# A change to a kernel

A Trainium2 kernel in raw Bass. Each change is traced through the code before it is run; then its result is given, and at the end why.

## The kernel

This version passes the check below. Parts that the changes do not touch are left out, as marked.

~~~python
from contextlib import ExitStack
import numpy as np
import concourse.bass as bass
from concourse import mybir
ALU = mybir.AluOpType
ACT = mybir.ActivationFunctionType
AX = mybir.AxisListType
F32 = mybir.dt.float32
F32R = mybir.dt.float32r
BF16 = mybir.dt.bfloat16
I32 = mybir.dt.int32
B, S, D = 8, 256, 128
TILES = B * S // 128
UNITS = 4
NCTX, DCTX = 512, 96
NLAYERS = 12
# ... lines 17 to 20 left out
RES = float(1.0 / np.sqrt(2.0))
BIG = 3.0e38
COLS = {
    "k": [("ident", 128), ("mhalf", 1), ("one", 1), ("m_q8", 1), ("m_k8", 1),
# ... lines 25 to 27 left out
    "f0": [("up", 4096), ("down", 4096), ("cent", 64), ("eb", 64), ("sup", 64), ("sdown", 128)],
    "a1": [("q", 512), ("k", 512), ("v", 128), ("o", 128), ("bo", 128)],
    "x1": [("q", 128), ("k", 128), ("v", 128), ("o", 128), ("bo", 128), ("bq", 1)],
    "f1": [("wg", 384), ("wu", 384), ("wd", 352)],
    "a2": [("q", 1024), ("k", 1024), ("v", 1024), ("o", 1024), ("bo", 128)],
# ... lines 33 to 39 stand in the diff
    "f3": [("w", 128), ("scale", 128), ("bias", 128)],
}
WIDTH = {name: sum(n for _, n in parts) for name, parts in COLS.items()}
def column(blob, key):
    at = 0
    for name, n in COLS[blob]:
        if name == key:
            return at, n
        at += n
    raise KeyError(key)
class Signal:
    __slots__ = ("queue", "place", "t", "value", "used")
    def __init__(self, queue, place, t, value=None):
        self.queue, self.place, self.t, self.value, self.used = queue, place, t, value, False
class Queue:
# ... lines 55 to 58 left out
    def push(self, op):
# ... lines 60 to 64 left out
        self.items.append((op.issue, op.after, sig))
        return sig
    def number(self):
        n = 0
        for _, _, sig in self.items:
# ... lines 70 to 73 left out
        seen = {}
        for issue, after, sig in self.items:
# ... lines 76 to 88 left out
class Op:
    __slots__ = ("queue", "issue", "after", "cost", "arrival")
    def __init__(self, queue, issue, after, cost, arrival=None):
        self.queue, self.issue, self.cost, self.arrival = queue, issue, cost, arrival
        self.after = tuple(s for s in after if s is not None)
# ... lines 94 to 96 left out
class Slot:
    def __init__(self, ap, r=None):
        self.ap, self.r, self.free, self.owner, self.heap = ap, r, (), None, None
    def release(self, *sigs):
        self.free, self.owner = tuple(s for s in sigs if s is not None), None
        if self.heap is not None:
            self.heap.back(self)
    def since(self):
        return max([0.0] + [x.t for x in self.free])
    def __getitem__(self, key):
        return self.ap[key]
class Store:
    def __init__(self, slots, keep=0):
        self.slots, self.keep = slots, keep
    def pick(self, chain, first):
        idle = [s for s in self.slots if s.owner is None]
        if not idle:
            return None
        if not first and sum(s.owner is not None and s.owner not in chain for s in self.slots) + self.keep >= len(self.slots):
            return None
        return min(idle, key=lambda s: s.since())
    def taken(self, slot):
        pass
class Heap:
    def __init__(self, cells, width, keep, view):
        self.cells, self.width, self.keep, self.view = [()] * cells, width, keep, view
    def pick(self, n, chain, first):
# ... lines 124 to 134 left out
        at = best[1]
        free = {x: None for c in self.cells[at:at + n] for x in c}
        slot = self.view(at * self.width, n * self.width)
        slot.free, slot.heap, slot.cells = tuple(free), self, (at, n)
        return slot
    def taken(self, slot):
        at, n = slot.cells
        self.cells[at:at + n] = [None] * n
    def back(self, slot):
        at, n = slot.cells
# ... lines 145 to 152 left out
class Banks:
    def __init__(self, heap, n, holds=None):
        self.heap, self.n, self.holds = heap, n, holds
    def pick(self, chain, first):
        if self.holds is not None and not first and sum(s.owner is not None for s in self.holds) >= 2:
            return None
        cells = self.heap.cells
        free = [i for i in range(0, len(cells), self.n) if all(cells[i + j] is not None for j in range(self.n))]
# ... lines 161 to 165 left out
        at = min(free, key=lambda i: (whole(i) and since(i) < first + 2000.0, since(i)))
        slot = self.heap.view(at * self.heap.width, self.n * self.heap.width)
        slot.free = tuple({x: None for j in range(self.n) for x in cells[at + j]})
# ... lines 169 to 174 left out
class Par:
    def __init__(self, *gens):
        self.gens = gens
# ... lines 178 to 180 left out
class Flag:
    def __init__(self):
        self.value = None
class Task:
    def __init__(self, gen, rank, parent=None, place=0):
        self.gen, self.rank, self.parent, self.place = gen, rank, parent, place
        self.root = parent.root if parent is not None else self
        self.want, self.left, self.results = None, 0, None
def weave(streams):
# ... lines 190 to 224 left out
    while tasks:
        options = []
        awake = [t for t in tasks if not isinstance(t.want, Flag) or t.want.value is not None]
        if not any(t.root is senior for t in awake):
# ... lines 229 to 250 left out
        _, task, what = min((o for o in options if o[0] <= first + 60.0), key=lambda o: (o[1].rank, o[0]))
# ... lines 252 to 266 left out
class Core:
    def __init__(self, nc, ctx, prefix):
        self.nc, self.ctx, self.prefix = nc, ctx, prefix
        names = ("pe", "act", "dve", "pool", "sp")
        qs = [Queue(ctx.enter_context(nc.semaphore(prefix + n)), {}) for n in names]
# ... lines 272 to 277 left out
    def line(self, name):
        return Line(self.ctx.enter_context(self.nc.semaphore(self.prefix + name)))
    def load(self, line, out, src, after=()):
        line.count += 16
        value = line.count
        n = size(out)
        def arrival(t):
            return Signal(line, None, t + 2000.0 + n * 128 * 4 / 180.0, value)
        return Op(self.sp, lambda e: e.dma_start(out, src).then_inc(line.sem, 16), after, 60.0, arrival)
    def mm(self, out, lhsT, rhs, start=True, stop=True, after=(), share=1):
        n = size(rhs) / 2.4 / share
        cost = 2 * max(107.0 / share, 2 * n) if lhsT.dtype == F32 else max(54.0, n)
        return Op(self.pe, lambda e: e.matmul(out, lhsT, rhs, start=start, stop=stop), after, cost)
    def tr(self, out, in_, after=()):
        n = in_.shape[0]
        ident = self.ident[0:n, 0:n]
        return Op(self.pe, lambda e: e.transpose(out, in_, ident), (self.constants,) + tuple(after), 107.0)
    def fn(self, out, in_, func=ACT.Copy, scale=1.0, bias=None, accum=None, after=()):
        ptrs = (not isinstance(scale, float)) + (bias is not None) + (accum is not None)
        cost = 70.0 + size(out) * 0.833 + 93.0 * ptrs
        kw = {} if accum is None else {"accum_out": accum}
        if bias is not None:
            kw["bias"] = bias
        return Op(self.act, lambda e: e.activation(out, in_, func, scale=scale, **kw), after, cost)
    def ts(self, out, in0, s1, op0, s2=None, op1=None, after=()):
        cost = 125.0 + size(out) * 1.04
        def issue(e):
            if op1 is None:
                return e.tensor_scalar(out, in0, s1, None, op0)
            return e.tensor_scalar(out, in0, s1, s2, op0, op1)
        return Op(self.dve, issue, after, cost)
    def tt(self, out, in0, in1, op, after=()):
        return Op(self.dve, lambda e: e.tensor_tensor(out, in0, in1, op), after, 70.0 + size(out) * 1.04)
    def stt(self, out, in0, scalar, in1, op0, op1, after=()):
        return Op(self.dve, lambda e: e.scalar_tensor_tensor(out, in0, scalar, in1, op0, op1), after,
                  70.0 + size(out) * 1.04)
    def copy(self, out, in_, after=()):
        return Op(self.dve, lambda e: e.tensor_copy(out, in_), after, 90.0 + size(out) * 1.04)
    def red(self, out, in_, op, negate=False, absolute=False, after=()):
        kw = {}
        if negate:
            kw["negate"] = True
        if absolute:
            kw["apply_absolute_value"] = True
        return Op(self.dve, lambda e: e.tensor_reduce(out, in_, AX.X, op, **kw), after, 70.0 + size(in_) * 1.04)
    def dv(self, call, cost, after=()):
        return Op(self.dve, call, after, cost)
    def scan(self, out, d0, d1, op0, op1, after=()):
        return self.dv(lambda e: e.tensor_tensor_scan(out, d0, d1, 0.0, op0, op1), 70.0 + size(out) * 2.08, after)
    def recip(self, out, in_, after=()):
        return self.dv(lambda e: e.reciprocal(out, in_), 70.0 + size(out) * 8.3, after)
    def zero(self, out, after=()):
        return self.dv(lambda e: e.memset(out, 0.0), 70.0 + size(out) * 0.52, after)
    def ones(self, out, n, after=()):
        return Op(self.pool, lambda e: e.memset(out, 1.0), after, 100.0 + n)
    def p_ts(self, out, in0, s1, op0, s2, op1, after=()):
        return Op(self.pool, lambda e: e.tensor_scalar(out, in0, s1, s2, op0, op1), after, 140.0 + size(out) * 1.05)
    def p_tt(self, out, in0, in1, op, after=()):
        return Op(self.pool, lambda e: e.tensor_tensor(out, in0, in1, op), after, 100.0 + size(out) * 2.1)
    def p_rsqrt(self, out, in_, after=()):
        e = self.mhalf.to_broadcast(list(out.shape))
        return Op(self.pool, lambda p: p.tensor_tensor(out, in_, e, ALU.pow), (self.constants,) + tuple(after), 230.0 + size(out) * 165.0)
    def either(self, out, in0, in1, op, after=()):
        return Either(self.tt(out, in0, in1, op, after), self.p_tt(out, in0, in1, op, after))
    def evac(self, out, in_, after=()):
        return Either(self.fn(out, in_, after=after), self.copy(out, in_, after=after))
class Net(Core):
    def __init__(self, nc, ctx, blobs, x, ctxT, ctxR, idx, out, first=None):
# ... lines 346 to 348 left out
        self.x_in, self.ctxT_in, self.ctxR_in, self.idx_in, self.out = x, ctxT, ctxR, idx, out
        self.base = (nc.sbuf_base + 63) // 64 * 64
        self.end = self.base
        a = self.arena
        self.X = a("X", 4 * TILES * D)[0].rearrange("p (t d) -> p t d", d=D)
        mats = WIDTH["a1"] + WIDTH["x1"]
        self.areas = {"A": a("wA", 4 * WIDTH["f0"]), "K": a("wK", 4 * WIDTH["k"]),
                      "B": a("wB", 4 * max(WIDTH["a0"] + WIDTH["x0"], WIDTH["x2"] + WIDTH["f2"])),
                      "C": a("wC", 4 * max(mats + 1088, WIDTH["a3"]))}
        self.where = {"k": ("K", 0), "a0": ("B", 0), "x0": ("B", WIDTH["a0"]), "f0": ("A", 0), "a1": ("C", 0),
                      "x1": ("C", WIDTH["a1"]), "a2": ("A", 0), "x2": ("B", 0), "f2": ("B", WIDTH["x2"]), "a3": ("C", 0),
                      "x3": ("B", 0), "f3": ("B", WIDTH["x3"])}
        self.lines = {}
        self.ident = self.w("k", "ident")
        self.mhalf = self.w("k", "mhalf")
        self.sel = a("sel", 4096)[1]
# ... lines 365 to 376 stand in the diff
        self.any_nan, self.count = a("any_nan", 4)[0], a("count", 4)[0]
        self.here = [Flag() for _ in range(UNITS)]
        self.out_line = self.line("out_line")
        self.mixed = first.mixed if first else nc.dram_tensor("mixed", (B, 16, 8, 16, 16), F32).ap()
        store = lambda name, n, cols, keep: Store([Slot(*a(f"{name}{i}", 4 * cols)) for i in range(n)], keep)
# ... lines 382 to 384 left out
        for i, s in enumerate(self.ctx_s.slots):
            s.line = self.line(f"ctx_line{i}")
        cells = (nc.sbuf_usable_end - self.end) // 1024
        start, views = self.end, {}
        def view(at, n):
            if (at, n) not in views:
                views[at, n] = [nc.alloc_sbuf_tensor_at(f"{self.prefix}heap{at}_{n}{e}", [128, n], dt, offset=start + 4 * at)
                                for e, dt in (("", F32), ("_r", F32R))]
            f, r = views[at, n]
            return Slot(f[:, :], r[:, :])
        self.heap = Heap(cells, 256, KEEP, view)
        self.quart, self.mid, self.va, self.half, self.big = (Room(self.heap, n) for n in (256, 512, 576, 1024, 2048))
        self.res, self.out8 = self.mid, self.big
        places = lambda n: Store([Slot(None) for _ in range(n)], 1)
        self.unit_leave, self.batch_leave, self.head_leave = places(N_UNIT), places(N_BATCH), places(N_HEAD)
        self.psum = first.psum if first else ctx.enter_context(nc.psum_tensor("psum", [128, 4096], F32))
        banks = Heap(8, 512, 0, lambda at, n: Slot(self.psum[:, at:at + n]))
        self.single, self.pair, self.held = Banks(banks, 1), Banks(banks, 2), Banks(banks, 1, [])
        self.xsig = [None] * UNITS
        self.even = [None] * UNITS
        self.ready = {blob: Flag() for blob in COLS}
        self.checked = Flag()
        self.done = {blob: [Flag() for _ in range(UNITS)] for blob in COLS}
    def finish(self, blob, u, sig):
        self.xsig[u] = sig
        self.done[blob][u].value = sig
# ... lines 411 to 417 left out
    def w(self, blob, key):
        area, at = self.where[blob]
        c, n = column(blob, key)
        return self.areas[area][0][:, at + c:at + c + n]
    def fetch(self, blob, after=()):
        area, at = self.where[blob]
        line = self.line("w_" + blob)
# ... lines 425 to 433 left out
def ln_stats(k, src, after):
    n = len(src)
    st = yield k.small
    s = yield [k.dv(lambda e, i=i: e.bn_stats(st[:, 6 * i:6 * i + 6], src[i]), 200.0, (after,) + st.free)
               for i in range(n)]
    s = yield [k.dv(lambda e, i=i: e.bn_aggr(st[:, 24 + 2 * i:26 + 2 * i], st[:, 6 * i:6 * i + 6]), 100.0, (s,))
               for i in range(n)]
    st.stat = s
    s = yield k.ts(st[:, 32:32 + n], st[:, 25:24 + 2 * n:2], 1e-5, ALU.add, after=(s,))
    s = yield k.p_rsqrt(st[:, 36:36 + n], st[:, 32:32 + n], after=(s,))
    return st, s
def transposed(k, tiles, after, store=None):
# ... lines 446 to 454 left out
    st, s = yield from ln_stats(k, src, k.xsig[u])
# ... lines 456 to 461 left out
def bc(ap, shape):
    return ap.to_broadcast(shape)
def mixer0(k, u):
    W = lambda key: k.w("a0", key)
    wsig = yield k.ready["a0"]
    src = k.unit(u)
    xl, sx, st = yield from normed(k, u)
# ... lines 469 to 472 left out
    xs = yield k.mid
# ... lines 474 to 519 left out
    s2 = yield k.zero(head[:, :], after=head.free)
# ... lines 521 to 531 left out
    s2 = yield k.copy(P8, pre[:, 63:512:64], after=(sacc,) + ch.free)
    s2 = yield k.zero(ch[:, 0:8:4], after=(s2,))
# ... lines 534 to 557 left out
    h2, s2, _ = yield from transposed(k, tiles_of(kt), (s,))
# ... lines 559 to 579 left out
def heads8(k, blob, u, b, g, xT, xs, va, vsig, osb, nkt, cx, cs, scale, biased):
    W = lambda key: k.w(blob, key)
    K = lambda key: k.w("k", key)
    wsig = yield k.ready[blob]
    nk = 128 * nkt
    half = 256 * (b % 2)
# ... lines 586 to 591 left out
        key = "v" if blob == "x3" else "k"
# ... lines 593 to 658 left out
    st = yield [k.tr(p[:, 128 * qt:128 * qt + 128], mt[:, 128 * qt:128 * qt + 128], after=(s,) + p.free)
                for qt in range(2)]
    mt.release(st)
    s2 = yield k.tt(q2.r, p[:, 0:256], qs.r, ALU.add, after=(st,) + q2.free)
# ... lines 663 to 683 left out
    for _ in range(2):
        pt = yield k.big
        pts.append((pt, [None, None]))
    sm = yield k.small
# ... lines 688 to 722 left out
def batch8(k, blob, u, b, xT, xs, xb, xbs, nkt, scale, biased):
    W = lambda key: k.w(blob, key)
    wsig = yield k.ready[blob]
    cx = cs = None
    half = 256 * (b % 2)
# ... lines 728 to 739 left out
    one = yield k.ones(va[:, 8:144 * nkt:9], 16 * nkt, va.free)
# ... lines 741 to 751 left out
    on = yield k.quart
    for qt in range(2):
# ... lines 754 to 761 left out
        p4 = p.ap.rearrange("p (n c) -> p n c", c=32)
# ... lines 763 to 770 left out
    oT, s, s2 = yield from transposed(k, tiles_of(on, 2), (s,))
    on.release(s2)
    if blob == "x3":
        line = k.line(f"mix{b}")
# ... lines 775 to 778 left out
def evenly(k, b, va, vsig):
    W = lambda key: k.w("x0", key)
    even, _ = k.even[b // 2]
# ... lines 782 to 791 left out
    half = 128 * (b % 2)
    s = yield k.copy(even[:, half:half + 128], p[:, 256:384], after=(s,) + even.free)
    p.release(s)
def project_out(k, b, lhs, wo, s, wsig, xb, xbs, buf):
# ... lines 796 to 798 left out
    half = 256 * (b % 2)
# ... lines 800 to 803 left out
def attn8(k, blob, u, nkt, scale, biased):
    wsig = yield k.ready[blob]
    xl, s, st = yield from normed(k, u)
    st.release(s)
    xT, xs, s2 = yield from transposed(k, tiles_of(xl), (s,), k.res)
# ... lines 809 to 819 left out
    k.finish(blob, u, max(r, key=lambda s: s.place))
def check0(k):
    yield Rank(1, UNITS)
    after = yield from gone(k, "x0")
    ok = yield k.mid
    sm = yield k.small
    scale = 8 ** -0.5
# ... lines 827 to 842 left out
    k.checked.value = s
# ... lines 844 to 857 left out
def moe0(k, u):
    W = lambda key: k.w("f0", key)
    K = lambda key: k.w("k", key)
    wsig = yield k.ready["f0"]
    xl, s, st = yield from normed(k, u)
    st.release(s)
    xT, xs, s2 = yield from transposed(k, tiles_of(xl), (s,), k.res)
# ... lines 865 to 913 left out
    for i in range(33):
# ... lines 915 to 923 left out
        else:
            s = yield k.mm(p[:, 0:512], W("up")[:, 128 * i:128 * i + 128], xT[:, :], after=(xs, wsig) + p.free)
            rows = slice(32 * (i // 8), 32 * (i // 8) + 32)
# ... lines 927 to 947 left out
def batch128(k, blob, u, b, xT, xs, xb, xbs, scale):
    W = lambda key: k.w(blob, key)
    wsig = yield k.ready[blob]
    half = 256 * (b % 2)
# ... lines 952 to 973 left out
    sm = yield k.small
# ... lines 975 to 985 left out
    PT = yield k.half
    p4 = PT.ap.rearrange("p (n q) -> p n q", q=256)
# ... lines 988 to 990 left out
        s2 = yield [k.tr(p[:, 128 * n:128 * n + 128], P[:, 512 * t + 128 * n:512 * t + 128 * n + 128],
                         after=(s,) + p.free) for n in range(4)]
# ... lines 993 to 1015 left out
def normed_context(k, b):
    cx = yield k.ctx_s
    raw = yield k.mid
    line = cx.line
# ... lines 1020 to 1022 left out
    st, s = yield from ln_stats(k, src, s)
# ... lines 1024 to 1029 left out
    s2 = yield k.dv(lambda e: e.memset(cx[96:97, :], 1.0), 350.0, cx.free)
# ... lines 1031 to 1033 left out
def attn128(k, blob, u, scale):
    wsig = yield k.ready[blob]
    src = k.unit(u)
    st, s = yield from ln_stats(k, src, k.xsig[u])
    if blob == "x2":
        s = yield from renorm(k, st, s)
    xl = yield k.res
# ... lines 1041 to 1044 left out
    xT, xs, s2 = yield from transposed(k, tiles_of(xl), (s,), k.res)
# ... lines 1046 to 1052 left out
    k.finish(blob, u, max(r, key=lambda s: s.place))
# ... lines 1054 to 1079 left out
def ffn1(k, u):
    wsig = yield k.ready["f1"]
    xl, s, st = yield from normed(k, u)
# ... lines 1083 to 1089 left out
    xT, xs, s2 = yield from transposed(k, tiles_of(xq), (s,))
# ... lines 1091 to 1113 left out
    st = yield [k.tr(p[0:n, 128 * j:128 * j + 128], hq[:, 128 * j:128 * j + n], after=(s,) + p.free)
                for j, n in enumerate((128, 128, 96))]
# ... lines 1116 to 1127 left out
def heads64(k, b, g, qT, qsig, kT, ksig, vap, vsig, oT, causal, scale):
# ... lines 1129 to 1131 left out
    for qt in range(2):
        nk = qt + 1 if causal else 2
        n = 128 * nk
        sm = yield k.small
# ... lines 1136 to 1141 left out
        p4 = p.ap.rearrange("p (h n) -> p h n", h=4)
# ... lines 1143 to 1183 left out
def heads_a2(k, u, b, g, xT, xs, oT):
    wsig = yield k.ready["a2"]
    half = 256 * (b % 2)
    x = xT[:, half:half + 256]
    got = []
    for key, scale in (("q", 0.125), ("k", 1.0)):
# ... lines 1190 to 1206 left out
def batch_out64(k, b, oT, es, wo, wsig, xb, xbs):
# ... lines 1208 to 1213 left out
    half = 256 * (b % 2)
# ... lines 1215 to 1219 left out
    wsig = yield k.ready["a2"]
# ... lines 1221 to 1223 left out
def attn2(k, u):
    wsig = yield k.ready["a2"]
    xl, s, st = yield from normed(k, u)
    st.release(s)
    xT, xs, s2 = yield from transposed(k, tiles_of(xl), (s,), k.res)
# ... lines 1229 to 1236 left out
def heads_a3(k, u, b, g, cq, cqs, ck, cks, cv, cvs, oT):
    wsig = yield k.ready["a3u"]
    half = 256 * (b % 2)
    got = []
    for key, c, cs in (("q", cq, cqs), ("k", ck, cks)):
        ts = []
        for part, table in ((key, "cosT"), (key + "s", "sinT")):
            t = yield k.mid
            p = yield k.single
            at, _ = column("a3u", part)
# ... lines 1247 to 1259 left out
        a, sa, t, st = ts
# ... lines 1261 to 1264 left out
    _, e = yield from heads64(k, b, g, *got, vap, cvs, oT, False, 0.125)
    return e
def batch_a3(k, u, b, cq, cqs, ck, cks, cv, cvs, xb, xbs):
    wsig = yield k.ready["a3"]
# ... lines 1269 to 1271 left out
def attn3(k, u):
    wsig = yield k.ready["a3"]
    yield k.ready["a3u"]
    W = lambda key: k.w("a3", key)
    src = k.unit(u)
    st, s0 = yield from ln_stats(k, src, k.xsig[u])
    xl = yield k.res
    sx = yield [k.ts(xl[:, 128 * i:128 * i + 128], src[i], st[:, 24 + 2 * i:25 + 2 * i], ALU.subtract,
                     st[:, 36 + i:37 + i], ALU.mult, after=(s0,) + xl.free) for i in range(4)]
    xb = yield k.res
    xbs = yield k.p_tt(xb.ap.rearrange("p (t d) -> p t d", d=128), k.X[:, 4 * u:4 * u + 4, :],
                       xl.ap.rearrange("p (t d) -> p t d", d=128), ALU.add, after=(sx,) + xb.free)
    s = yield from renorm(k, st, s0)
    s = yield [k.ts(xl[:, 128 * i:128 * i + 128], src[i], st[:, 24 + 2 * i:25 + 2 * i], ALU.subtract,
                    st[:, 44 + i:45 + i], ALU.mult, after=(s, xbs)) for i in range(4)]
    st.release(s)
    xT, xs, s2 = yield from transposed(k, tiles_of(xl), (s,), k.res)
    xl.release(s2)
    cs = []
    for key, bias in (("dq", k.bdq), ("dkv", k.bdkv)):
# ... lines 1292 to 1295 left out
        s = yield k.stt(c.r, p[:, :], bias, c.r, ALU.add, ALU.subtract, after=(s,))
# ... lines 1297 to 1303 left out
    cvs = yield k.tt(cv.ap.rearrange("p (t c) -> p t c", c=64), p[:, 0:256].rearrange("p (t c) -> p t c", c=64),
                     bc(k.bvc[:, None, :], [128, 4, 64]), ALU.add, after=(s,) + cv.free)
    p.release(cvs)
    r = yield Par(*[allowed(k.batch_leave, batch_a3(k, u, 2 * u + i, *cs, cv, cvs, xb, xbs)) for i in range(2)])
    for b in (cs[0], cs[2], cv, xb):
# ... lines 1309 to 1326 stand in the diff
    s = yield k.mm(pa[:, 0:9], x, W("gate")[:, 0:9], after=(xs, wsig) + pa.free)
    s = yield k.mm(pa[:, 128:256], x, W("w12"), after=(s,))
    s2 = yield k.tt(sm[:, 0:9], pa[:, 0:9], W("gb")[:, 0:9], ALU.add, after=(s,) + sm.free)
    s2 = yield k.fn(sm[:, 0:9], sm[:, 0:9], ACT.Tanh, scale=0.5, after=(s2,))
    s2 = yield k.ts(sm[:, 0:9], sm[:, 0:9], 0.5, ALU.mult, 0.5, ALU.add, after=(s2,))
    s2 = yield k.tt(sm[:, 16:24], sm[:, 0:8], W("xb"), ALU.add, after=(s2,))
    s2 = yield k.red(sm[:, 24:25], sm[:, 16:24], ALU.max, after=(s2,))
    s2 = yield k.ts(sm[:, 16:24], sm[:, 16:24], sm[:, 24:25], ALU.is_equal, after=(s2,))
    s2 = yield k.scan(sm[:, 32:40], W("ones8"), sm[:, 16:24], ALU.mult, ALU.add, after=(s2,))
    s2 = yield k.stt(sm[:, 16:24], sm[:, 32:40], 1.0, sm[:, 16:24], ALU.is_equal, ALU.mult, after=(s2,))
    s2 = yield k.tt(sm[:, 32:40], sm[:, 16:24], sm[:, 0:8], ALU.mult, after=(s2,))
    s2 = yield k.red(sm[:, 25:26], sm[:, 32:40], ALU.add, after=(s2,))
# ... lines 1339 to 1348 stand in the diff
    pa.release(s)
    for o, key, bias in ((0, "e1", "eb1"), (576, "e2", "eb2")):
        p = yield k.single
        s3 = yield k.mm(p[:, :], x, W(key), after=(xs, wsig) + p.free)
        s = yield k.tt(hw[:, o:o + 512], p[:, :], W(bias), ALU.add, after=(s3,) + hw.free)
        p.release(s)
        if o == 0:
            st = yield k.fn(z, h1, ACT.Tanh, scale=0.5, after=(s,) + hw.free)
    s3 = yield k.stt(z, z, 1.0, h1, ALU.add, ALU.mult, after=(s, st))
    s3 = yield k.stt(z, z, 0.5, h2, ALU.mult, ALU.mult, after=(s3,))
    v = lambda ap: ap.rearrange("p (e h) -> p e h", h=64)
    s = yield [k.dv(lambda e, j=j: e.bn_stats(sm[:, 64 + 6 * j:70 + 6 * j], z[:, 64 * j:64 * j + 64]), 135.0, (s3,))
               for j in range(9)]
    s = yield [k.dv(lambda e, j=j: e.bn_aggr(sm[:, 120 + 2 * j:122 + 2 * j], sm[:, 64 + 6 * j:70 + 6 * j]), 100.0, (s,))
               for j in range(9)]
    s2 = yield k.ts(sm[:, 64:73], sm[:, 121:138:2], 1e-5, ALU.add, after=(s,))
    s2 = yield k.p_rsqrt(sm[:, 74:83], sm[:, 64:73], after=(s2,))
    s2 = yield k.tt(sm[:, 64:73], sm[:, 74:83], sm[:, 40:49], ALU.mult, after=(s2, sgate))
    s = yield k.tt(v(z), v(z), bc(sm[:, 120:138:2, None], [128, 9, 64]), ALU.subtract, after=(s,))
    s = yield k.tt(v(z), v(z), bc(sm[:, 64:73, None], [128, 9, 64]), ALU.mult, after=(s, s2))
    s = yield k.copy(hw[:, 1728:1729], sm[:, 48:49], after=(s, sgate))
    s = yield k.copy(hw[:, 1729:1737], sm[:, 40:48], after=(s,))
    sm.release(s)
    zT = yield k.mid
    p = yield k.single
    st = yield [k.tr(p[:, 128 * j:128 * j + 128], z[:, 128 * j:128 * j + 128], after=(s,) + p.free) for j in range(4)]
    e = yield k.evac(zT.ap, p.ap, after=(st,) + zT.free)
# ... lines 1376 to 1378 left out
    st = yield k.tr(p[0:73, 0:128], hw[:, 1664:1737], after=(s,) + p.free)
    hw.release(st)
    e2 = yield k.evac(zS[0:73, 0:128], p[0:73, 0:128], after=(st,) + zS.free)
    p.release(e2)
    p = yield k.single
    s = yield k.mm(p[:, 0:128], zS[0:73, 0:128], W("w3")[0:73, :], stop=False, after=(e2, wsig) + p.free)
    s = yield [k.mm(p[:, 0:128], zT[:, 128 * j:128 * j + 128], W("e3")[:, 128 * j:128 * j + 128], start=False,
# ... lines 1386 to 1392 stand in the diff
    W = lambda key: k.w("f3", key)
    wsig = yield k.ready["f3"]
    xl, s, st = yield from normed(k, u)
    st.release(s)
    xT, xs, s2 = yield from transposed(k, tiles_of(xl), (s,), k.res)
    xl.release(s2)
    y = yield k.mid
# ... lines 1400 to 1404 left out
    s = yield k.tt(v(y.ap), v(p.ap), bc(W("scale")[:, None, :], [128, 4, 128]), ALU.mult, after=(s,) + y.free)
    p.release(s)
    s = yield k.tt(v(y.ap), v(y.ap), bc(W("bias")[:, None, :], [128, 4, 128]), ALU.add, after=(s,))
    s = yield k.ts(y.ap, y.ap, 100.0, ALU.min, -100.0, ALU.max, after=(s,))
    x = k.X[:, 4 * u:4 * u + 4, :]
    s = yield k.tt(x, v(y.ap), x, ALU.add, after=(s,))
    y.release(s)
    k.finish("f3", u, s)
def leave(k, u):
    x = k.X[:, 4 * u:4 * u + 4, :]
    yield k.load(k.out_line, k.out[:, 4 * u:4 * u + 4, :], x, after=(k.xsig[u],))
def gone(k, *blobs):
    sigs = []
    for blob in blobs:
        for u in range(UNITS):
            sigs.append((yield k.done[blob][u]))
    return tuple(sigs)
def prep_start(k):
# ... lines 1423 to 1425 left out
    line = k.line("x_line")
# ... lines 1427 to 1433 left out
    W = lambda key: k.w("a0", key)
# ... lines 1435 to 1439 left out
    sm = []
# ... lines 1441 to 1446 left out
        slot.free = (s,)
    return s
def prep_plain(k, blob, *before):
    after = yield from gone(k, *before)
    k.ready[blob].value = yield k.fetch(blob, after)
# ... lines 1452 to 1456 left out
def prep_f1(k):
    for key, out in (("wg", k.wgT), ("wu", k.wuT), ("wd", k.wdT)):
        at, n = column("f1", key)
# ... lines 1460 to 1472 left out
        if key == "wd":
            s = yield k.fn(out[:, 0:256], p[:, 0:256], after=(s,))
            s = yield k.fn(out[0:96, 256:384], p[0:96, 256:384], after=(s,))
        else:
            s = yield k.fn(out, p[:, 0:352], after=(s,))
        p.release(s)
    k.ready["f1"].value = s
def prep_a2(k):
    s = yield Op(k.pool, lambda e: e.memset(k.tri, 0.0), (), 200.0)
    k.tri_sig = yield Op(k.pool, lambda e: e.affine_select(out=k.tri, in_=k.tri, compare_op=ALU.is_ge, fill=-1e30, base=0,
                                                           pattern=[[-1, 128]], channel_multiplier=1), (s,), 300.0)
    yield from prep_plain(k, "a2", "f0")
def prep_x2(k):
    after = yield from gone(k, "a0", "x0")
    W = lambda key: k.w("x2", key)
# ... lines 1488 to 1491 left out
    for key in ("k", "v"):
        p = yield k.single
        s2 = yield k.mm(p[0:97, 0:128], L[0:97, 0:97], W(key)[0:97, :], after=(s, w) + p.free)
        e = yield k.copy(W(key)[0:97, :], p[0:97, 0:128], after=(s2,))
        p.release(e)
    p = yield k.single
    s2 = yield k.mm(p[:, 0:1], W("q"), W("b1"), after=(w,) + p.free)
    L.release(s2)
    s = yield k.tt(W("bq"), p[:, 0:1], W("bq"), ALU.add, after=(s2,))
    p.release(s)
    s = yield k.ts(W("q"), W("q"), W("g1"), ALU.mult, after=(s,))
    k.ready["x2"].value = s
def prep_f2(k):
# ... lines 1505 to 1537 stand in the diff
    p = yield k.single
    s2 = yield k.mm(p[0:73, 0:128], L[0:73, 0:73], W("w3")[0:73, :], stop=False, after=(s, w) + p.free)
    s2 = yield [k.mm(p[0:73, 0:128], W("ebn")[:, 73 * j:73 * j + 73], W("e3")[:, 128 * j:128 * j + 128], start=False,
                     stop=j == 3) for j in range(4)]
    L.release(s2)
    s = yield k.copy(W("w3")[0:73, :], p[0:73, 0:128], after=(s2,))
    p.release(s)
    s = yield k.ts(W("e3"), W("e3"), W("eg"), ALU.mult, after=(s,))
    k.ready["f2"].value = s
def prep_a3(k):
    after = yield from gone(k, "a1", "x1", "f1")
    W = lambda key: k.w("a3", key)
# ... lines 1550 to 1554 left out
    s = yield k.copy(k.bdq, p[:, 0:1], after=(s,))
    s = yield k.copy(k.bdkv, p[:, 1:2], after=(s,))
    s = yield k.copy(k.bvc, p[:, 64:128], after=(s,))
# ... lines 1558 to 1562 left out
        s2 = yield [k.mm(p[64 * c:64 * c + 64, 128 * i:128 * i + 128], W("upv")[64 * c:64 * c + 64, 64 * i:64 * i + 64],
                         W("wo")[64 * c:64 * c + 64, 128 * i:128 * i + 128], after=(w,) + p.free) for c in range(2)]
    s = yield k.copy(W("wo"), p[:, :], after=(s, s2))
    p.release(s)
    k.ready["a3"].value = s
def prep_a3u(k):
    after = yield from gone(k, "f0", "a2")
    for i in range(2):
        raw = yield k.big
        s = yield k.load(k.line(f"w_a3u{i}"), raw.ap, k.dram["a3u"][:, 2048 * i:2048 * i + 2048], after=raw.free + after)
        c = slice(2048 * i, 2048 * i + 2048)
        s = yield k.copy(k.upH[:, c], raw.ap, after=(s,) + after)
        s = yield k.tt(k.upL[0:64, c], raw[0:64, :], k.upH[0:64, c], ALU.subtract, after=(s,))
        raw.release(s)
    k.ready["a3u"].value = s
def prep_f3(k):
    after = yield from gone(k, "x2", "f2")
# ... lines 1580 to 1582 left out
    k.ready["f3"].value = yield k.ts(w, w, -1.0, ALU.add, after=(s,))
def unit_stream(k, u):
# ... lines 1585 to 1589 left out
              lambda: attn8(k, "x3", u, 4, 8 ** -0.5, True), lambda: ffn3(k, u)]
    for n, layer in enumerate(layers[:NLAYERS]):
        yield Rank(n + STAG / 10 * u, u)
        p = yield k.unit_leave
        if n == 1 and k.general:
# ... lines 1595 to 1600 stand in the diff
def program(k):
    preps = [(prep_rest(k, None), (-2, 0)), (prep_start(k), (-3, 0))]
    later = [lambda: prep_plain(k, "x0"), lambda: prep_f0(k), lambda: prep_plain(k, "a1"),
             lambda: prep_plain(k, "x1"), lambda: prep_f1(k), lambda: prep_a2(k), lambda: prep_x2(k),
             lambda: prep_f2(k), lambda: prep_a3(k), lambda: prep_a3u(k), lambda: prep_plain(k, "x3", "x2", "f2"),
# ... lines 1606 to 1611 stand in the diff
        k = Net(nc, ctx, *tensors)
        program(k)
        g = Net(nc, ctx, *tensors, first=k)
        program(g)
        if k.checked.value is None:
            k.checked.value = k.xsig[0]
        k.checked.value.used = True
# ... lines 1619 to 1622 left out
        def both(e, name):
# ... lines 1624 to 1628 left out
            e.wait_ge(k.dve.sem, k.checked.value.value)
            with e.If(e.value_load(k.flag[0:1, 0:1], min_val=0, max_val=1) != 0):
                for q in (k.pe, k.act, k.dve, k.pool):
                    e.wait_ge(q.sem, q.items[-1][2].value)
# ... lines 1633 to 1637 left out
        def _(e):
            both(e, "sp")
        @block.tensor
        def _(e):
            both(e, "pe")
        @block.scalar
        def _(e):
            both(e, "act")
        @block.vector
        def _(e):
            both(e, "dve")
        @block.gpsimd
        def _(e):
# ... lines 1651 to 1656 left out
def col(v):
    return pad(np.asarray(v).reshape(-1, 1))
def rows(v):
    return np.broadcast_to(np.asarray(v).reshape(1, -1), (128, np.asarray(v).size))
# ... lines 1661 to 1674 left out
def constants():
# ... lines 1676 to 1685 left out
    one = lambda m: m.astype(f).reshape(128, 1)
# ... lines 1687 to 1689 left out
def layout(i):
# ... lines 1691 to 1702 left out
    b["f0"] = {"up": a(p + "W_up").transpose(1, 0, 2).reshape(128, 4096), "down": tiles(a(p + "W_down").reshape(4096, 128)),
               "cent": a(p + "centroids").T, "eb": rows(a(p + "expert_biases")), "sup": a(p + "Ws_up"),
               "sdown": pad(a(p + "Ws_down"))}
    p = "L1_attn_"
    b["a1"] = {"q": stack8(a(p + "Wq")), "k": stack8(a(p + "Wk")), "v": a(p + "Wk"), "o": a(p + "Wo"),
               "bo": rows(a(p + "bo"))}
    p = "L1_xattn_"
    b["x1"] = {"q": a(p + "Wq"), "k": pad(below(a(p + "Wk"), a(p + "bk"))), "v": pad(below(a(p + "Wv"), a(p + "bv"))),
               "o": a(p + "Wo"), "bo": rows(a(p + "bo")), "bq": col(a(p + "bq"))}
    p = "L1_ffn_"
    three = lambda w: tiles(np.concatenate([w, z((32, 128), w.dtype)], 0))
    b["f1"] = {"wg": three(a(p + "w_gate")), "wu": three(a(p + "w_up")), "wd": a(p + "w_down")}
    p = "L2_attn_"
    b["a2"] = {"q": a(p + "Wq"), "k": a(p + "Wkv")[:, :1024], "v": a(p + "Wkv")[:, 1024:], "o": tiles(a(p + "Wo")),
               "bo": rows(a(p + "bo"))}
    p = "L2_xattn_"
    b["x2"] = {"q": a(p + "Wq"), "k": pad(below(a(p + "Wk"), a(p + "bk"))), "v": pad(below(a(p + "Wv"), a(p + "bv"))),
               "o": a(p + "Wo"), "bo": rows(a(p + "bo")), "bq": col(a(p + "bq")), "g1": col(a(p + "ln1_g")),
               "b1": col(a(p + "ln1_b")), "g2": col(a(p + "ln2_g")),
               "b2": col(np.concatenate([a(p + "ln2_b"), np.ones(1, np.float32)]))}
    p = "L2_ffn_"
    ebn = z((8, 64, 4, 73), np.float32)
    for e in range(8):
        ebn[e, :, e // 2, 65 + e] = a(p + "sel_ln_b")
    ebn = ebn.reshape(4, 128, 4, 73)[np.arange(4), :, np.arange(4)].transpose(1, 0, 2).reshape(128, 292)
    b["f2"] = {"w12": np.concatenate([a(p + "sw1").T, a(p + "sw2").T], 1),
               "b12": rows(np.concatenate([a(p + "sb1"), a(p + "sb2")])),
               "w3": pad(np.concatenate([a(p + "sw3").T, a(p + "sb3")[None], a(p + "eb3")], 0)),
               "g": col(np.concatenate([a(p + "s_ln_g"), np.ones(64, np.float32)])),
               "b": col(a(p + "s_ln_b")),
               "gate": np.concatenate([a(p + "eg_w").T, a(p + "sg_w").T, z((128, 7), np.float32)], 1),
               "gb": rows(np.concatenate([a(p + "eg_b"), a(p + "sg_b"), z(7, np.float32)])), "xb": rows(a(p + "exp_bias")),
# ... lines 1735 to 1741 stand in the diff
               "lnb": np.broadcast_to(a(p + "ln_bias").reshape(128, 1), (128, 128)), "upv": tiles(a(p + "w_up_v")),
               "wo": tiles(a(p + "w_out").T), "cosT": cos, "sinT": sin}
    both = lambda w: np.concatenate([w.T, w.T], 0)
    b["a3u"] = {"q": both(a(p + "w_up_q")), "qs": both(swapped(a(p + "w_up_q"))), "k": both(a(p + "w_up_k")),
                "ks": both(swapped(a(p + "w_up_k")))}
    p = "L3_xattn_"
    vw = below(a(p + "v_w").T, a(p + "v_b"))
    b["x3"] = {"q": stack8(a(p + "q_w").T), "v": pad(stack8(vw)), "vv": pad(vw), "o": a(p + "o_w").T,
               "bo": rows(a(p + "o_b")), "bq": stack8(a(p + "q_b").reshape(1, 128)).reshape(4, 128).T}
    p = "L3_ffn_"
    b["f3"] = {"w": a(p + "weights").T, "scale": rows(a(p + "scale")), "bias": rows(a(p + "bias"))}
    blobs = {}
    for name, parts in COLS.items():
        blobs[name] = np.ascontiguousarray(np.concatenate([b[name][key] for key, _ in parts], 1))
        assert blobs[name].shape == (128, WIDTH[name]) and blobs[name].dtype == np.float32, name
# ... lines 1757 to 1763 stand in the diff
    arrays.update(in_x_dram=x, in_ctxT_dram=ctxT, in_ctxR_dram=ctxR, in_idx_dram=idx)
    ap = {n: nc.dram_tensor(n, v.shape, mybir.dt.from_np(v.dtype), kind="ExternalInput").ap() for n, v in arrays.items()}
    out = nc.dram_tensor("out_0_dram", (B, S, D), F32, kind="ExternalOutput").ap()
    byrow = lambda t: t.rearrange("b (t p) d -> p (b t) d", p=128)
    decoder(nc, {n: ap[f"in_{n}_dram"] for n in blobs}, byrow(ap["in_x_dram"]), ap["in_ctxT_dram"], ap["in_ctxR_dram"],
# ... lines 1769 to 1777 left out
~~~

## The check

Each version is built for the chip and then run in the instruction-level simulator with its race detector on. The run must end, and the outputs must be finite and agree with the reference within bounds. A version can fail by a data race, a semaphore race, a deadlock, NaN or inf, wrong values, a read of memory that it has not written, or a refusal by the build. The simulator fills memory that was never written with NaN and refuses most reads of bytes that still belong to an earlier tile.

## Change 1, to the kernel above

~~~diff
--- before.py
+++ after.py
@@ -33,7 +33,7 @@
     "x2": [("q", 128), ("k", 128), ("v", 128), ("o", 128), ("bo", 128), ("bq", 1), ("g1", 1), ("b1", 1), ("g2", 1), ("b2", 1)],
     "f2": [("w12", 128), ("b12", 128), ("w3", 128), ("g", 1), ("b", 1), ("gate", 16), ("gb", 16),
            ("xb", 8), ("e1", 512), ("e2", 512), ("e3", 512), ("eb1", 512), ("eb2", 512), ("ones8", 8), ("eg", 1),
-           ("ebn", 292)],
+           ("ebn", 292), ("tok", 512), ("p16", 16)],
     "a3": [("dq", 128), ("dkv", 128), ("lns", 1), ("lnb", 128), ("upv", 512), ("wo", 1024), ("cosT", 256), ("sinT", 256)],
     "a3u": [("q", 1024), ("qs", 1024), ("k", 1024), ("ks", 1024)],
     "x3": [("q", 512), ("v", 512), ("vv", 128), ("o", 128), ("bo", 128), ("bq", 4)],
@@ -365,12 +365,15 @@
         derived = self.areas["C"][0][:, mats:]
         self.wgT, self.wuT, self.wdT = derived[:, 0:352], derived[:, 352:704], derived[:, 704:1088]
         self.upH, self.upL = self.areas["A"][1][:, 0:4096], self.areas["A"][1][:, 4096:8192]
-        self.bdq, self.bdkv, self.bvc, self.member = (a(n, 4 * c)[0] for n, c in (("bdq", 1), ("bdkv", 1), ("bvc", 64),
-                                                                                  ("member", 16)))
+        self.bdq, self.bdkv, self.bvc, self.slot_row, self.slot_at, self.slot_part, self.xm = (
+            a(n, 4 * c)[0] for n, c in (("bdq", 1), ("bdkv", 1), ("bvc", 64), ("slot_row", 256), ("slot_at", 8),
+                                        ("slot_part", 2), ("xm", 512)))
+        self.xm_turn = Store([Slot(self.xm[:, 0:256])])
+        self.gathered, self.shared = [Flag() for _ in range(UNITS)], [Flag() for _ in range(UNITS)]
         self.tri = nc.alloc_sbuf_tensor_at(self.prefix + "tri", [128, 128], BF16, offset=self.end)[:, :]
         self.end += 256
-        self.idx_i = nc.alloc_sbuf_tensor_at(self.prefix + "idx_i", [128, 4], I32, offset=self.end)[:, :]
-        self.end += 64
+        self.idx_i = nc.alloc_sbuf_tensor_at(self.prefix + "idx_i", [128, 516], I32, offset=self.end)[:, :]
+        self.end += 2112
         self.flag = nc.alloc_sbuf_tensor_at(self.prefix + "flag", [128, 1], I32, offset=self.end)[:, :]
         self.end += 64
         self.seen = a("seen", 2048)[0]
@@ -1309,18 +1312,82 @@
         b.release(*r)
     k.finish("a3", u, max(r, key=lambda s: s.place))
 def ffn2(k, u):
+    W = lambda key: k.w("f2", key)
     wsig = yield k.ready["f2"]
     xl, s, st = yield from normed(k, u)
     st.release(s)
     xT, xs, s2 = yield from transposed(k, tiles_of(xl), (s,), k.res)
-    xl.release(s2)
-    r = yield Par(*[ffn2_tile(k, u, i, xT, xs, wsig) for i in range(4)])
-    xT.release(*r)
-    k.finish("f2", u, max(r, key=lambda s: s.place))
-def ffn2_tile(k, u, i, xT, xs, wsig):
+    hot = yield k.half
+    p = yield k.single
+    h = yield [k.p_ts(hot[:, 256 * i:256 * i + 256], k.slot_row, k.slot_tok[:, 4 * u + i:4 * u + i + 1], ALU.is_equal, 1.0,
+                      ALU.mult, after=(k.slot_sig,) + hot.free) for i in range(4)]
+    s = yield [k.mm(p[:, 0:256], xl[:, 128 * i:128 * i + 128], hot[:, 256 * i:256 * i + 256], start=i == 0, stop=i == 3,
+                    after=(s, h) + p.free) for i in range(4)]
+    xl.release(s, s2)
+    hot.release(s)
+    turn = yield k.xm_turn
+    s = yield k.tt(turn.ap, p[:, 0:256], turn.ap, ALU.add, after=(s,) + turn.free)
+    p.release(s)
+    turn.release(s)
+    k.gathered[u].value = s
+    hw = yield k.half
+    p = yield k.single
+    s = yield [k.mm(p[:, 128 * i:128 * i + 128], xT[:, 128 * i:128 * i + 128], W("w12"), after=(xs, wsig) + p.free)
+               for i in range(4)]
+    xT.release(s)
+    v = lambda i: hw[:, 256 * i:256 * i + 256].rearrange("p (t c) -> p t c", c=64)
+    b = lambda c: bc(W("b12")[:, None, c:c + 64], [128, 4, 64])
+    p4 = p.ap.rearrange("p (t c) -> p t c", c=128)
+    s = yield k.tt(v(0), p4[:, :, 0:64], b(0), ALU.add, after=(s,) + hw.free)
+    t = yield k.fn(v(2), v(0), ACT.Tanh, scale=0.5, after=(s,))
+    s = yield k.tt(v(1), p4[:, :, 64:128], b(64), ALU.add, after=(s,))
+    p.release(s)
+    s = yield k.stt(v(2), v(2), 1.0, v(0), ALU.add, ALU.mult, after=(s, t))
+    s = yield k.stt(v(2), v(2), 0.5, v(1), ALU.mult, ALU.mult, after=(s,))
+    z = [hw[:, 512 + 64 * i:576 + 64 * i] for i in range(4)]
+    st, s = yield from ln_stats(k, z, s)
+    s = yield [k.ts(z[i], z[i], st[:, 24 + 2 * i:25 + 2 * i], ALU.subtract, st[:, 36 + i:37 + i], ALU.mult, after=(s,))
+               for i in range(4)]
+    st.release(s)
+    zT = yield k.mid
+    o = yield k.dv(lambda e: e.memset(zT[64:65, :], 1.0), 340.0, zT.free)
+    p = yield k.single
+    s = yield [k.tr(p[0:64, 128 * i:128 * i + 128], z[i], after=(s,) + p.free) for i in range(4)]
+    hw.release(s)
+    e = yield k.evac(zT[0:64, :], p[0:64, :], after=(s,) + zT.free)
+    p.release(e)
+    p = yield k.single
+    s = yield [k.mm(p[:, 128 * i:128 * i + 128], zT[0:65, 128 * i:128 * i + 128], W("w3")[0:65, :], after=(o, e) + p.free)
+               for i in range(4)]
+    zT.release(s)
+    x = k.X[:, 4 * u:4 * u + 4, :].rearrange("p t d -> p (t d)")
+    s = yield k.tt(x, p.ap, x, ALU.add, after=(s,))
+    p.release(s)
+    k.shared[u].value = s
+def experts2(k, units):
+    yield k.ready["f2"]
+    for u in units:
+        yield k.gathered[u]
+    got = k.xm_turn.slots[0].free[0]
+    ys = yield Par(*[ffn2_tile(k, i, k.xm[:, 128 * i:128 * i + 128], got) for i in range(2)])
+    for u in units:
+        s = yield k.shared[u]
+        hot = yield k.half
+        h = yield [k.p_ts(hot[:, 512 * i:512 * i + 512], k.w("f2", "tok"), k.slot_at[:, 4 * i + u:4 * i + u + 1], ALU.is_equal,
+                          1.0, ALU.mult, after=(k.slot_sig,) + hot.free) for i in range(2)]
+        p = yield k.single
+        for t in range(4):
+            s2 = yield [k.mm(p[:, 128 * t:128 * t + 128], hot[:, 512 * i + 128 * t:512 * i + 128 * t + 128],
+                             k.xm[:, 256 + 128 * i:384 + 128 * i], start=i == 0, stop=i == 1, after=(h, ys[i]) + p.free)
+                        for i in range(2)]
+        hot.release(s2)
+        x = k.X[:, 4 * u:4 * u + 4, :].rearrange("p t d -> p (t d)")
+        s = yield k.tt(x, p.ap, x, ALU.add, after=(s, s2))
+        p.release(s)
+        k.finish("f2", u, s)
+def ffn2_tile(k, i, x, xs):
     W = lambda key: k.w("f2", key)
-    x = xT[:, 128 * i:128 * i + 128]
-    tile = 4 * u + i
+    wsig = yield k.ready["f2"]
     sm = yield k.small
     hw = yield k.big
     pa = yield k.single
@@ -1339,10 +1406,9 @@
     s2 = yield k.tt(sm[:, 26:27], sm[:, 25:26], sm[:, 8:9], ALU.subtract, after=(s2,))
     s2 = yield k.fn(sm[:, 26:27], sm[:, 26:27], ACT.Tanh, scale=0.5, after=(s2,))
     s2 = yield k.ts(sm[:, 27:28], sm[:, 26:27], 0.5, ALU.mult, 0.5, ALU.add, after=(s2,))
-    ind = k.member[:, tile:tile + 1]
-    s2 = yield k.tt(sm[:, 27:28], sm[:, 27:28], ind, ALU.mult, after=(s2, k.member_sig))
+    s2 = yield k.tt(sm[:, 27:28], sm[:, 27:28], k.slot_part[:, i:i + 1], ALU.mult, after=(s2, k.slot_sig))
     sgate = yield k.ts(sm[:, 40:48], sm[:, 16:24], sm[:, 27:28], ALU.mult, after=(s2,))
-    sgate = yield k.ts(sm[:, 48:49], sm[:, 27:28], -1.0, ALU.mult, 1.0, ALU.add, after=(sgate,))
+    sgate = yield k.ts(sm[:, 48:49], sm[:, 27:28], -1.0, ALU.mult, after=(sgate,))
     h1, h2, z = hw[:, 0:576], hw[:, 576:1152], hw[:, 1152:1728]
     s = yield k.tt(hw[:, 512:576], pa[:, 128:192], W("b12")[:, 0:64], ALU.add, after=(s2,) + hw.free)
     s = yield k.tt(hw[:, 1088:1152], pa[:, 192:256], W("b12")[:, 64:128], ALU.add, after=(s,))
@@ -1386,7 +1452,7 @@
                     stop=j == 3, after=(e, wsig)) for j in range(4)]
     zT.release(s)
     zS.release(s)
-    s = yield k.tt(k.X[:, tile, :], p[:, 0:128], k.X[:, tile, :], ALU.add, after=(s,))
+    s = yield k.evac(k.xm[:, 256 + 128 * i:384 + 128 * i], p[:, 0:128], after=(s,))
     p.release(s)
     return s
 def ffn3(k, u):
@@ -1505,33 +1571,31 @@
     after = yield from gone(k, "a0", "x0")
     W = lambda key: k.w("f2", key)
     w = yield k.fetch("f2", after)
-    line = k.line("idx_line")
     ix = yield k.small
-    s = yield k.load(line, k.idx_i, k.idx_in)
-    s = yield k.copy(ix[:, 0:4], k.idx_i, after=(s,) + ix.free)
-    s = yield k.ts(ix[:, 4:8], ix[:, 0:4], 0.0, ALU.is_lt, after=(s,))
-    s = yield k.stt(ix[:, 0:2], ix[:, 4:6], float(B), ix[:, 0:2], ALU.mult, ALU.add, after=(s,))
-    s = yield k.stt(ix[:, 2:4], ix[:, 6:8], float(S), ix[:, 2:4], ALU.mult, ALU.add, after=(s,))
-    six = yield k.stt(ix[:, 4:6], ix[:, 0:2], float(S), ix[:, 2:4], ALU.mult, ALU.add, after=(s,))
-    big = yield k.big
-    p = yield k.single
-    sio = yield Op(k.pool, lambda e: e.iota(big[:, 0:512].bitcast(I32), pattern=[[1, 512]], base=0, channel_multiplier=0),
-                   big.free, 600.0)
-    sio = yield k.copy(big[:, 512:1024], big[:, 0:512].bitcast(I32), after=(sio,))
-    for q in range(4):
-        t = yield k.ts(ix[:, 8:10], ix[:, 4:6], -512.0 * q, ALU.add, after=(six,) if q == 0 else (s,))
-        for j in range(2):
-            s = yield k.ts(big[:, 1024 + 512 * j:1536 + 512 * j], big[:, 512:1024], ix[:, 8 + j:9 + j], ALU.is_equal,
-                           after=(sio, t) if q == 0 else (t, s2))
-        for i in range(4):
-            n = 4 * q + i
-            s2 = yield [k.mm(p[:, n:n + 1], big[:, 1024 + 512 * j + 128 * i:1024 + 512 * j + 128 * i + 128],
-                             k.w("k", "one"), start=j == 0, stop=j == 1, after=(s,) + p.free) for j in range(2)]
-    big.release(s2)
-    ix.release(s2)
-    s = yield k.ts(k.member, p[:, 0:16], 1.0, ALU.min, after=(s2,))
-    p.release(s)
-    k.member_sig = s
+    fl = yield k.half
+    s = yield k.load(k.line("idx_line"), k.idx_i, k.idx_in)
+    s = yield k.copy(fl[:, 0:516], k.idx_i, after=(s,) + fl.free)
+    s = yield k.ts(fl[:, 516:1024], fl[:, 0:508], 0.0, ALU.is_lt, after=(s,))
+    s = yield k.ts(ix[:, 0:8], fl[:, 508:516], 0.0, ALU.is_lt, after=(s,) + ix.free)
+    for at, n, m in ((0, 256, B), (256, 252, S)):
+        s = yield k.stt(fl[:, at:at + n], fl[:, 516 + at:516 + at + n], float(m), fl[:, at:at + n], ALU.mult, ALU.add, after=(s,))
+    s = yield k.stt(fl[:, 508:512], ix[:, 0:4], float(S), fl[:, 508:512], ALU.mult, ALU.add, after=(s,))
+    s = yield k.stt(fl[:, 512:514], ix[:, 4:6], float(B), fl[:, 512:514], ALU.mult, ALU.add, after=(s,))
+    s = yield k.stt(fl[:, 514:516], ix[:, 6:8], float(S), fl[:, 514:516], ALU.mult, ALU.add, after=(s,))
+    s = yield k.stt(k.slot_row, fl[:, 0:256], float(S), fl[:, 256:512], ALU.mult, ALU.add, after=(s,))
+    s = yield k.stt(ix[:, 8:10], fl[:, 512:514], float(S), fl[:, 514:516], ALU.mult, ALU.add, after=(s,))
+    for u in range(UNITS):
+        s = yield k.ts(k.slot_at[:, u:u + 5:4], ix[:, 8:10], -512.0 * u, ALU.add, after=(s,))
+    for i in range(2):
+        s = yield k.ts(fl[:, 0:256], k.slot_row, ix[:, 8 + i:9 + i], ALU.is_equal, after=(s,))
+        s = yield k.red(ix[:, 10 + i:11 + i], fl[:, 0:256], ALU.add, after=(s,))
+    s = yield k.recip(k.slot_part, ix[:, 10:12], after=(s,))
+    ix.release(s)
+    fl.release(s)
+    k.slot_sig = s
+    k.slot_tok = W("p16")
+    s = yield k.zero(k.xm[:, 0:256])
+    k.xm_turn.slots[0].free = (s,)
     L = yield k.quart
     s = yield k.ts(L[0:73, 0:73], k.ident[0:73, 0:73], W("g")[0:73, :], ALU.mult, after=(w,) + L.free)
     s = yield k.tt(L[0:73, 64:65], L[0:73, 64:65], W("b")[0:73, :], ALU.add, after=(s,))
@@ -1595,6 +1659,8 @@
             k.even[u] = ((yield k.quart), (yield k.mid))
         yield from layer()
         p.release()
+        if n == 8:
+            yield k.done["f2"][u]
         if n == 1 and k.general:
             yield from settle0(k, u)
     yield from leave(k, u)
@@ -1606,6 +1672,8 @@
              lambda: prep_f3(k), lambda: check0(k)]
     need = [1, 2, 3, 4, 5, 6, 7, 8, 9, 9, 10, 11, 1]
     preps += [(g(), (PRE * n - 1, -1)) for g, n in zip(later, need) if n < NLAYERS]
+    if NLAYERS > 8:
+        preps.append((experts2(k, list(range(UNITS))), (8, -1)))
     weave(preps + [(unit_stream(k, u), (0, u)) for u in range(UNITS)])
 def decoder(nc, *tensors):
     with ExitStack() as ctx:
@@ -1735,7 +1803,9 @@
                "e1": a(p + "ew1").reshape(512, 128).T, "e2": a(p + "ew2").reshape(512, 128).T,
                "e3": tiles(a(p + "ew3").transpose(0, 2, 1).reshape(512, 128)), "eb1": rows(a(p + "eb1")),
                "eb2": rows(a(p + "eb2")), "ones8": np.ones((128, 8), np.float32),
-               "eg": col(np.concatenate([a(p + "sel_ln_g")] * 2)), "ebn": ebn}
+               "eg": col(np.concatenate([a(p + "sel_ln_g")] * 2)), "ebn": ebn,
+               "tok": rows(np.arange(512, dtype=np.float32)),
+               "p16": (np.arange(128)[:, None] + 128 * np.arange(16)).astype(np.float32)}
     p = "L3_attn_"
     twice = lambda w: np.concatenate([w, w], 1)
     b["a3"] = {"dq": twice(a(p + "w_down_q").T), "dkv": twice(a(p + "w_down_kv").T), "lns": col(a(p + "ln_scale")),
@@ -1757,7 +1827,8 @@
     ctx = a("ctx_768")
     ctxT = np.concatenate([ctx.transpose(2, 0, 1), np.ones((1, B, NCTX), np.float32)], 0)
     ctxR = ctx.reshape(B * 4, 128, DCTX).transpose(1, 0, 2)
-    idx = np.concatenate([a("L2_ffn_index_b").reshape(2, 128).T, a("L2_ffn_index_t").reshape(2, 128).T], 1)
+    ib, it = a("L2_ffn_index_b"), a("L2_ffn_index_t")
+    idx = np.concatenate([rows(ib), rows(it), ib.reshape(2, 128).T, it.reshape(2, 128).T], 1)
     return blobs, a("x"), np.ascontiguousarray(ctxT), np.ascontiguousarray(ctxR), np.ascontiguousarray(idx)
 def build(nc, blobs, x, ctxT, ctxR, idx):
     arrays = {f"in_{n}_dram": v for n, v in blobs.items()}
~~~

### Trace

1. Hunks in order.
- `COLS["f2"]` gains `tok` 512 and `p16` 16, in area B.
- `member` goes. `slot_row` 256, `slot_at` 8, `slot_part` 2 and `xm` 512 arrive, with a one-slot store `xm_turn` and flags `gathered` and `shared`. `idx_i` becomes [128, 516].
- `ffn2` does a one-hot gather matmul into `xm[:, 0:256]`, then the shared expert on all tokens.
- `experts2` runs two `ffn2_tile` calls on gathered slots, then scatters by matmul.
- `ffn2_tile` takes `slot_part`, drops the `1 +` in `sm[48]`, and writes `xm[:, 256:512]`.
- `prep_f2` computes indices.
- Streams wait on `done["f2"]` after n == 8; `experts2` is added at rank (8, -1); host arrays change.

2. Widths. f2 was 426 + 2560 + 8 + 1 + 292 = 3287 columns and is now 3815; x2 is 645, so area B needs at least 4460 columns. Growth is at most 2112 (B) + about 3136 (arena, less `member`) + 2048 (`idx_i`) = 7296 bytes. The heap takes what remains in 1024-byte cells, so it loses about seven or eight. Its total and `KEEP` are not printed, so no space total can be formed.

3. Index layout. The host gives columns 0:256 = b, 256:512 = t, both repeated over partitions, then 512:514 and 514:516 per partition. `fl` is a half, 1024 columns. The sign mask of 0:508 fills 516:1024; that of 508:516 goes to `ix[:, 0:8]`. Trip (0, 256, B) uses mask 516:772. Trip (256, 252, S) uses 772:1024. Columns 508:512 take `ix[0:4]`, 512:514 take `ix[4:6]`, 514:516 take `ix[6:8]`. Every column is corrected once. `slot_at[:, u:u + 5:4]` writes u and u + 4; u = 3 gives 3 and 7, inside 8, and the reader uses `4 * i + u`. Each DVE step carries `after=(s,)`, which matters because the Trainium skill's VectorE page says the DRAIN does not make same-engine read-after-write safe.

4. Who orders the read of `p16`? The Pool `p_ts` waits `k.slot_sig` and `hot.free`, and the `slot_sig` chain never waits the fetch `w`. Is the DMA unordered with that read? `ffn2` first takes `k.ready["f2"]`, whose value is a DVE op emitted after `L`'s `after=(w,)` op. `normed` then emits its `ln_stats` DVE ops later on the same queue, and its `p_rsqrt` on Pool waits one of them. DVE is strict FIFO, so that count can be reached only after DVE itself waited for `w`. The hot-one ops follow `p_rsqrt` on Pool. The same path orders `tok` in `experts2`. The missing direct wait is therefore covered through the DVE count.

5. Gather. `mm(p[:, 0:256], xl tile, hot tile)` gives [d, slot] = sum over tokens of xl[t, d] * hot[t, slot], four matmuls with start at i = 0 and stop at 3. `p16` column 4u + i is partition + 128(4u + i), matching `b * 256 + t` with two tiles per batch. `xm[:, 0:256]` is zeroed, then each unit adds its p. Is the first add over unwritten bytes? `k.xm_turn.slots[0].free = (s,)` is the zero's signal and `turn.free` is waited. Each release replaces `free` with the latest DVE add, and `experts2` takes it only after all four flags; an in-order DVE makes that last signal cover all four. A token not selected contributes 0 times a finite value.

6. Buffers in `ffn2`. `xl.release(s, s2)` covers both the gather and the transposes. `xT.release(s)` follows the w12 matmuls, its only readers. `hw` uses 0:256, 256:512, 512:768, and z[i] is at 512 + 64i, matching `v(2)`. ACT writes `v(2)` after the DVE write that waited `hw.free`; the later `stt` waits `(s, t)`. `p.release(s)` comes at the second bias add, after both PSUM reads.

7. Shared output. `zT[64:65]` is set to one by `o`, rows 0:64 by the evacuation, and the matmul waits `(o, e)` over K = 65. Row 64 of the prepared w3 is sb3 plus the s_ln_b product, because L's column 64 holds `b` on top of the diagonal. Does this matmul read w3 without `wsig`? PE waited `wsig` at the w12 matmuls of this unit, so that order holds. The four column groups sharing one bank are each single start matmuls, and nothing accumulates later.

8. Arithmetic. Formerly a member got (1 - g) * shared + g * expert. Now shared is added to all tokens, and each slot gives -(g/c) * shared + (g/c) * expert. `sm[40:49]` scales all nine groups and `hw[1728:1737]` scales the bias rows, so the output is linear in the gate. With c duplicates each slot contributes 1/c and the sum is one full delta. `slot_part` is the reciprocal of a count that includes the slot itself, so it is never 1/0. `sm[16:24]` is a selection independent of c.

9. Scatter. hot[slot, tok] compares `tok` 0..511 with row - 512u. For t = 0..3 the two matmuls over i fill p[:, 128t:128t+128], start then stop, before the next group opens, so the clearing of the whole bank's bits, as the Trainium skill's PSUM page describes, hurts no open group. They wait `h` and `ys[i]`. The last add waits `shared[u]` and `s2`, then `finish` sets `xsig`.

10. Area B reuse. x3 and f3 overwrite f2 only after all of `done["f2"]`. Each of those signals follows the tiles, the Pool reads of `tok` and the unit's shared path, so the readers are ended. `xm` is not reused within one net; the second net's work is behind the waits in `both`.

11. Could the build-time scheduler deadlock? Units release `p` of `unit_leave` before `yield k.done["f2"][u]`, and `ffn2` ends without needing `experts2`. A waiting unit holds no slot of this layer. `xm_turn` is released with no acquisition in between. `experts2` holds nothing while it awaits `gathered`, and holds nothing at `shared[u]`. Two tiles replace sixteen, so bank and big-slot demand falls. The lines choosing the senior task are left out, though the printed line excludes tasks waiting on unset Flags from `awake`.

12. Legality. `p_ts` on Pool has SBUF operands and a [128, 1] scalar; no Pool op touches PSUM. Evacuation to `xm` is one plain copy. `memset` begins at partition 64, a quadrant start.

13. Weighing. The riskiest access is the Pool read of `p16`, closed by `p_rsqrt` waiting on a DVE op placed after the `w` wait. What stays open is heap pressure in the unprinted scheduler. No fault was found, so a pass is forecast.

Verdict before the run: it passes the check (chance of passing: 80 in 100).

### Result

The version passed the check.

## Why change 1 passed

A near version failed with a data race:

~~~text
RaceCondition: Serialization hazard (Pool instruction with Q7 core 4 writing SBUF partitions 64-79 then Pool instruction with Q7 core 0 writing SBUF partitions 64-79): the earlier instruction is Pool instruction #583 and engine Pool is only synchronized with Pool instructions through #578 when the current instruction issues; two Q7 cores both reading, or both writing, the same 16 SBUF partitions at the same time can corrupt data and hang the Pool engine (seen on trn2 hardware). Make the Pool engine wait for the earlier instruction's completion before it issues the current one.
Earlier instruction:
[cut]
~~~

From that version to this one:

~~~diff
--- before.py
+++ after.py
@@ -369,4 +369,5 @@
             a(n, 4 * c)[0] for n, c in (("bdq", 1), ("bdkv", 1), ("bvc", 64), ("slot_row", 256), ("slot_at", 8),
                                         ("slot_part", 2), ("xm", 512)))
+        self.xm_turn = Store([Slot(self.xm[:, 0:256])])
         self.gathered, self.shared = [Flag() for _ in range(UNITS)], [Flag() for _ in range(UNITS)]
         self.tri = nc.alloc_sbuf_tensor_at(self.prefix + "tri", [128, 128], BF16, offset=self.end)[:, :]
@@ -1325,5 +1326,9 @@
     xl.release(s, s2)
     hot.release(s)
-    k.gathered[u].value = (p, s)
+    turn = yield k.xm_turn
+    s = yield k.tt(turn.ap, p[:, 0:256], turn.ap, ALU.add, after=(s,) + turn.free)
+    p.release(s)
+    turn.release(s)
+    k.gathered[u].value = s
     hw = yield k.half
     p = yield k.single
@@ -1346,5 +1351,5 @@
     st.release(s)
     zT = yield k.mid
-    o = yield Op(k.pool, lambda e: e.memset(zT[64:65, :], 1.0), zT.free, 500.0)
+    o = yield k.dv(lambda e: e.memset(zT[64:65, :], 1.0), 340.0, zT.free)
     p = yield k.single
     s = yield [k.tr(p[0:64, 128 * i:128 * i + 128], z[i], after=(s,) + p.free) for i in range(4)]
@@ -1362,13 +1367,8 @@
 def experts2(k, units):
     yield k.ready["f2"]
-    xm = k.xm[:, 0:256]
-    for i, u in enumerate(units):
-        p, s = yield k.gathered[u]
-        if i == 0:
-            got = yield k.copy(xm, p[:, 0:256], after=(s,))
-        else:
-            got = yield k.tt(xm, p[:, 0:256], xm, ALU.add, after=(s, got))
-        p.release(got)
-    ys = yield Par(*[ffn2_tile(k, i, xm[:, 128 * i:128 * i + 128], got) for i in range(2)])
+    for u in units:
+        yield k.gathered[u]
+    got = k.xm_turn.slots[0].free[0]
+    ys = yield Par(*[ffn2_tile(k, i, k.xm[:, 128 * i:128 * i + 128], got) for i in range(2)])
     for u in units:
         s = yield k.shared[u]
@@ -1595,4 +1595,6 @@
     k.slot_sig = s
     k.slot_tok = W("p16")
+    s = yield k.zero(k.xm[:, 0:256])
+    k.xm_turn.slots[0].free = (s,)
     L = yield k.quart
     s = yield k.ts(L[0:73, 0:73], k.ident[0:73, 0:73], W("g")[0:73, :], ALU.mult, after=(w,) + L.free)
~~~

The easiest place to break is the ones row for the shared expert's bias. It is written by `o = yield k.dv(lambda e: e.memset(zT[64:65, :], 1.0), 340.0, zT.free)`, so it runs on DVE and uses no Q7 core.

The near version gave the same memset to `k.pool`. The Q7 cores are counted from the operand's start partition, as the message's two core numbers for partitions 64-79 bear out, so an operand starting at 64 gives core 0 the block 64-79. In a Pool instruction on 128 partitions from 0, core 4 has that block. `zT.free` orders only the tile's earlier users. It makes Pool wait for no recent Pool instruction, and different target buffers do not help. The message states the rule: two cores both writing the same 16 partitions need a completion wait. It shows Pool synchronized through #578 while #583 was still open.

The earlier instruction is cut. It is likely a full-height write such as the `p_rsqrt` in `ln_stats`, or a `p_ts` into `hot`.

The printed Pool operands of the new code start at partition 0, so each block stays with one core. The kernel already writes `cx[96:97, :]` through `k.dv`. The hunks adding `xm_turn` and moving the sum change how long a PSUM bank is held. The message does not speak to that.

On a chip. No chip run of this version is shown, and a pass in the simulator leaves that open.

The trace in hindsight. The forecast was right. No single step decided it: steps 4 to 10 closed ordering, arithmetic and reuse, and the recounts hold (3287, 3815, 4460, 7296, masks 516:772 and 772:1024).

Step 13 calls the Pool read of `p16` the riskiest access, which is a judgement of risk. The near run shows that the engine of the row-64 memset also deserved a check. Step 12 met that line but closed it with "`memset` begins at partition 64, a quadrant start", which is true yet does not touch the core hazard. Its engine, DVE, is what matters, and overlap between Q7 cores was never tested.

Step 2 left the space total open and step 11 rested partly on left-out scheduler lines. The pass settles both for this build.

To carry over. When a change adds a compute instruction starting above partition 0, check whether it runs on Pool: its Q7 cores count from that start, so it needs a completion wait or an explicit drain after any unfinished Pool instruction in which another core has the same 16 partitions, both reading or both writing them, even in another buffer. A DVE instruction does not raise this Q7 hazard.
